# Routed slots: the token transpose moves from TensorE and PSUM to an SBUF DMA transpose from slot 4 on

A Trainium2 kernel in raw Bass, reviewed for correctness before it was run.

## The reference

~~~python
import numpy as np
import jax
import jax.numpy as jnp
def _softmax(x, axis=-1):
    return jax.nn.softmax(x, axis=axis)
def _gelu(x):
    return jax.nn.gelu(x, approximate=True)
def _silu(x):
    return jax.nn.silu(x)
def _sigmoid(x):
    return jax.nn.sigmoid(x)
def _layernorm(x, axis=-1, eps=1e-05):
    m = jnp.mean(x, axis=axis, keepdims=True)
    v = jnp.var(x, axis=axis, keepdims=True)
    return (x - m) / jnp.sqrt(v + eps)
def _scatter_add(tgt, idx, src, axis=0):
    return tgt.at[idx].add(src)
def _segment_sum(src, seg, n):
    return jax.ops.segment_sum(src, seg, n)
kernel_name = 'mk_xattn_ffn_d1_seqx_r4_061976'
def setup_inputs(seed: int=0):
    np.random.seed(seed)
    _w = jnp.asarray
    def _rec_inputs():
        import jax
        import jax.numpy as jnp
        _rk = jax.random.key(seed)
        x = 7.22e-05 + 1 * jax.random.normal(jax.random.fold_in(_rk, 1), (8, 256, 512), jnp.float32)
        _lenS = 256 - jax.random.randint(jax.random.fold_in(_rk, 7), (8,), 0, max(1, 256 // 4) + 1, jnp.int32)
        _lenS2 = 256 - jax.random.randint(jax.random.fold_in(_rk, 8), (8,), 0, max(1, 256 // 4) + 1, jnp.int32)
        _ctx_2048P = jax.random.normal(jax.random.fold_in(_rk, 11), (8, 16, 512), jnp.float32)
        _ctx_2048c = jax.random.dirichlet(jax.random.fold_in(_rk, 511), 0.3 * jnp.ones((16,), jnp.float32), (8, 256))
        _ctx_2048t = jnp.einsum('bsk,bkd->bsd', _ctx_2048c, _ctx_2048P)
        _ctx_2048t = _ctx_2048t * jax.lax.rsqrt(jnp.mean(jnp.square(_ctx_2048t)) + 1e-12) * 0.953939
        ctx_2048 = 4.13588e-05 + 0.999923 * (_ctx_2048t + 0.3 * jax.random.normal(jax.random.fold_in(_rk, 611), (8, 256, 512), jnp.float32))
        return (x, ctx_2048)
    x, ctx_2048 = _rec_inputs()
    def _L0_xattn_setup():
        import jax, jax.numpy as jnp
        import numpy as np
        import math
        EMBED = 512
        HEADS = 32
        GROUPS = 8
        GROUP_HEADS = HEADS // GROUPS
        HEAD_DIM = EMBED // HEADS
        B, S = (4, 256)
        key = jax.random.key(seed)
        ks = jax.random.split(key, 8)
        sc = 0.02
        return {'q': jax.random.normal(ks[0], (B, S, EMBED), jnp.float32), 'k': jax.random.normal(ks[1], (B, S, EMBED), jnp.float32), 'v': jax.random.normal(ks[2], (B, S, EMBED), jnp.float32), 'Wq': jax.random.normal(ks[3], (EMBED, EMBED), jnp.float32) * sc, 'Wk': jax.random.normal(ks[4], (GROUPS * HEAD_DIM, EMBED), jnp.float32) * sc, 'Wv': jax.random.normal(ks[5], (GROUPS * HEAD_DIM, EMBED), jnp.float32) * sc, 'Wfc': jax.random.normal(ks[6], (EMBED, EMBED), jnp.float32) * sc, 'bfc': jnp.zeros((EMBED,), jnp.float32)}
    _L0_xattn_all = _L0_xattn_setup()
    _L0_xattn_in = {k: v for k, v in _L0_xattn_all.items() if k in ('Wq', 'Wk', 'Wv', 'Wfc', 'bfc')}
    del _L0_xattn_all
    def _L0_ffn_setup():
        import jax, jax.numpy as jnp
        import numpy as np
        N_EXPERTS = 8
        TOP_K = 2
        N_GROUP = 4
        TOPK_GROUP = 2
        ROUTED_SCALE = 1.0
        def _group_limited_topk(scores):
            T, N = scores.shape
            E = N // N_GROUP
            group_scores = scores.reshape(T, N_GROUP, E).max(axis=-1)
            _, gidx = jax.lax.top_k(group_scores, TOPK_GROUP)
            gmask = jax.nn.one_hot(gidx, N_GROUP, dtype=scores.dtype).sum(1)
            smask = jnp.repeat(gmask, E, axis=1)
            masked = jnp.where(smask > 0, scores, jnp.zeros((), scores.dtype))
            topk_w, topk_i = jax.lax.top_k(masked, TOP_K)
            return (topk_w, topk_i)
        key = jax.random.key(seed)
        ks = jax.random.split(key, 8)
        B, S, H, F, FS, N = (2, 256, 512, 352, 704, N_EXPERTS)
        std = jnp.float32(0.02)
        return {'hidden_states': jax.random.normal(ks[0], (B, S, H), jnp.float32), 'gate_weight': jax.random.normal(ks[1], (N, H), jnp.float32) * std, 'gate_w': jax.random.normal(ks[2], (N, F, H), jnp.float32) * std, 'up_w': jax.random.normal(ks[3], (N, F, H), jnp.float32) * std, 'down_w': jax.random.normal(ks[4], (N, H, F), jnp.float32) * std, 'sh_gate_w': jax.random.normal(ks[5], (FS, H), jnp.float32) * std, 'sh_up_w': jax.random.normal(ks[6], (FS, H), jnp.float32) * std, 'sh_down_w': jax.random.normal(ks[7], (H, FS), jnp.float32) * std}
    _L0_ffn_all = _L0_ffn_setup()
    _L0_ffn_in = {k: v for k, v in _L0_ffn_all.items() if k in ('gate_weight', 'gate_w', 'up_w', 'down_w', 'sh_gate_w', 'sh_up_w', 'sh_down_w')}
    del _L0_ffn_all
    return {'x': x, 'ctx_2048': ctx_2048, 'L0_xattn_Wq': _L0_xattn_in['Wq'], 'L0_xattn_Wk': _L0_xattn_in['Wk'], 'L0_xattn_Wv': _L0_xattn_in['Wv'], 'L0_xattn_Wfc': _L0_xattn_in['Wfc'], 'L0_xattn_bfc': _L0_xattn_in['bfc'], 'L0_ffn_gate_weight': _L0_ffn_in['gate_weight'], 'L0_ffn_gate_w': _L0_ffn_in['gate_w'], 'L0_ffn_up_w': _L0_ffn_in['up_w'], 'L0_ffn_down_w': _L0_ffn_in['down_w'], 'L0_ffn_sh_gate_w': _L0_ffn_in['sh_gate_w'], 'L0_ffn_sh_up_w': _L0_ffn_in['sh_up_w'], 'L0_ffn_sh_down_w': _L0_ffn_in['sh_down_w']}
def reference(x, ctx_2048, L0_xattn_Wq, L0_xattn_Wk, L0_xattn_Wv, L0_xattn_Wfc, L0_xattn_bfc, L0_ffn_gate_weight, L0_ffn_gate_w, L0_ffn_up_w, L0_ffn_down_w, L0_ffn_sh_gate_w, L0_ffn_sh_up_w, L0_ffn_sh_down_w):
    import jax
    import jax.numpy as jnp
    def _L0_xattn_ref(q, k, v, Wq, Wk, Wv, Wfc, bfc):
        import jax, jax.numpy as jnp
        import numpy as np
        import math
        EMBED = 512
        HEADS = 32
        GROUPS = 8
        GROUP_HEADS = HEADS // GROUPS
        HEAD_DIM = EMBED // HEADS
        B, S = (4, 256)
        N, S_, _ = q.shape
        qh = (q @ Wq.T).reshape(N, S_, HEADS, HEAD_DIM).transpose(0, 2, 1, 3)
        kh = (k @ Wk.T).reshape(N, S_, GROUPS, HEAD_DIM).transpose(0, 2, 1, 3)
        vh = (v @ Wv.T).reshape(N, S_, GROUPS, HEAD_DIM).transpose(0, 2, 1, 3)
        kh = jnp.repeat(kh, GROUP_HEADS, axis=1)
        vh = jnp.repeat(vh, GROUP_HEADS, axis=1)
        score = jnp.einsum('bhqd,bhkd->bhqk', qh, kh) / math.sqrt(HEAD_DIM)
        attn = jax.nn.softmax(score, axis=-1)
        out = jnp.einsum('bhqk,bhkd->bhqd', attn, vh)
        out = out.transpose(0, 2, 1, 3).reshape(N, S_, EMBED)
        return out @ Wfc.T + bfc
    def _L0_ffn_ref(hidden_states, gate_weight, gate_w, up_w, down_w, sh_gate_w, sh_up_w, sh_down_w):
        import jax, jax.numpy as jnp
        import numpy as np
        N_EXPERTS = 8
        TOP_K = 2
        N_GROUP = 4
        TOPK_GROUP = 2
        ROUTED_SCALE = 1.0
        def _group_limited_topk(scores):
            T, N = scores.shape
            E = N // N_GROUP
            group_scores = scores.reshape(T, N_GROUP, E).max(axis=-1)
            _, gidx = jax.lax.top_k(group_scores, TOPK_GROUP)
            gmask = jax.nn.one_hot(gidx, N_GROUP, dtype=scores.dtype).sum(1)
            smask = jnp.repeat(gmask, E, axis=1)
            masked = jnp.where(smask > 0, scores, jnp.zeros((), scores.dtype))
            topk_w, topk_i = jax.lax.top_k(masked, TOP_K)
            return (topk_w, topk_i)
        B, S, H = hidden_states.shape
        h = hidden_states.reshape(-1, H)
        logits = h.astype(jnp.float32) @ gate_weight.astype(jnp.float32).T
        scores = jax.nn.softmax(logits, axis=-1)
        topk_w, topk_i = _group_limited_topk(scores)
        topk_w = (topk_w * ROUTED_SCALE).astype(h.dtype)
        wmat = (jax.nn.one_hot(topk_i, N_EXPERTS, dtype=topk_w.dtype) * topk_w[..., None]).sum(axis=1)
        g = jnp.einsum('th,nfh->ntf', h, gate_w)
        u = jnp.einsum('th,nfh->ntf', h, up_w)
        e = jnp.einsum('ntf,nhf->nth', jax.nn.silu(g) * u, down_w)
        routed = jnp.einsum('nth,tn->th', e, wmat)
        sg = h @ sh_gate_w.T
        su = h @ sh_up_w.T
        shared = jax.nn.silu(sg) * su @ sh_down_w.T
        return (routed + shared).reshape(B, S, H)
    x = x + _L0_xattn_ref(_layernorm(x, axis=-1), ctx_2048, ctx_2048, L0_xattn_Wq, L0_xattn_Wk, L0_xattn_Wv, L0_xattn_Wfc, L0_xattn_bfc)
    x = x + _L0_ffn_ref(_layernorm(x, axis=-1), L0_ffn_gate_weight, L0_ffn_gate_w, L0_ffn_up_w, L0_ffn_down_w, L0_ffn_sh_gate_w, L0_ffn_sh_up_w, L0_ffn_sh_down_w)
    return x
_drawn_inputs = setup_inputs
def setup_inputs(seed=0):
    import zlib
    import numpy as np
    out = dict(_drawn_inputs(seed))
    spreads = {'L0_xattn_bfc': (0.0, 0.1)}
    factors = {'L0_xattn_Wq': 7.54,
     'L0_xattn_Wk': 7.594,
     'L0_ffn_gate_weight': 5.648,
     'L0_ffn_gate_w': 4.899,
     'L0_ffn_up_w': 4.799,
     'L0_ffn_down_w': 4.803,
     'L0_ffn_sh_gate_w': 4.299,
     'L0_ffn_sh_up_w': 4.216,
     'L0_ffn_sh_down_w': 4.208}
    for name, (base, spread) in spreads.items():
        noise = np.random.default_rng([zlib.crc32(name.encode()), seed]).standard_normal(out[name].shape)
        drawn = base * np.exp(spread * noise) if base else spread * noise
        out[name] = jnp.asarray(drawn.astype(out[name].dtype))
    for name, factor in factors.items():
        out[name] = (out[name] * factor).astype(out[name].dtype)
    return out
~~~

## The kernel before

This version passed the check below.

Parts that the change does not touch are left out, as marked.

~~~python
from contextlib import ExitStack
import concourse.bass as bass
from concourse import mybir
F32 = mybir.dt.float32
BF16 = mybir.dt.bfloat16
I32 = mybir.dt.int32
F16 = mybir.dt.float16
ALU = mybir.AluOpType
ACT = mybir.ActivationFunctionType
AX = mybir.AxisListType
P = 128
D = 512
KD = D // P
BATCH, SEQ = 8, 256
T = BATCH * SEQ
TILES = T // P
HEADS, GROUPS, HD = 32, 8, 16
HPG = HEADS // GROUPS
SCALE = HD ** -0.5
EPS = 1e-5
NE, F = 8, 352
SH = 2
FT = [(0, 128), (128, 128), (256, 96)]
GU_W = KD * 2 * F
HALF = GU_W // 2
CUTS = 2 * (NE + SH)
X_SCALE = 1024.0
TOP_EXP = 14
NF = len(FT)
FP = NF * P
DN_W = NF * D
ROOT_BITS = float(0x5F3759DF + (15 << 23))
SLOTS = 2 * T // P + NE - 1
BLOCKS, BT = 4, 512
TPB = BT // P
KQ = 1 + KD
PARTS_Q = (0, 0, 1)
PARTS_K = (0, 1, 0)
STACK = len(PARTS_Q) * HD
ROWS = STACK + 2
SIDES, SIDE = 2, P // 2
MG, HH, UB = 2, 2, BT // SEQ
UG = MG * UB
UNITS = BLOCKS * KD
NM = 2 * SIDES * MG * HH * UB
XT_BANKS = (6, 7, 1, 2)
Q_BANKS = ((1, 2, 3, 4),) * 3 + ((2, 3, 4, 2),)
ONE = 2.0 ** 15
Q_CUT = 2.0 ** -20
K_TOP = 11
FILLS = 4
VW = 32
FREE = 16
HELD = 5
CUTS_P2 = CUTS - 2 * HELD
EARLY = TILES // 2
CUT_W = 8
PA, PB, PC = SH * EARLY, SLOTS, SH * (TILES - EARLY)
def build(nc, x, ctxT, wqT, wkvT, wfcT, bfc, gwT, wgu, wdn, out):
    def dram(name, shape, dt=F32):
        return nc.dram_tensor(name, shape, dt, kind="Internal").ap()
# ... lines 62 to 74 left out
    with ExitStack() as ctx:
        def sb(name, shape, dt=F32):
            return ctx.enter_context(nc.sbuf_tensor("sb_" + name, shape, dt))
        def sem(name):
            return ctx.enter_context(nc.semaphore(name))
        psum = ctx.enter_context(nc.psum_tensor("psum", [P, 8 * 512], F32))
# ... lines 81 to 197 left out
        mvs = [mv[:], small(400, 2 * TPB).rearrange("p (a c) -> p a c", c=2)]
        rstds, warm = [rstd[:], small(408, TPB)], small(416, TPB)
        wq_squares = small(420, 2)
        WQ = BLOCKS
        w_max_first = small(136 + P, P)[0:NE + SH]
        nm = [rows[0:NM, 4 * D + s * P:4 * D + (s + 1) * P].bitcast(F16)
              .rearrange("p (s t) -> p s t", s=2) for s in range(2)]
        MXT = 2 * P
        res_in, x2_sb, xn2_sb = [row(0), row(1)], [row(2), row(3)], [row(4), row(5)]
        lnT = [row(6), row(7)]
        xb_sb = lnT
        ln16 = [zero_row[:].bitcast(F16), ln16_sb[:].bitcast(F16)]
        w_max_rows = row(6)[0:NE + SH, 0:P]
        tok_in, xT, mid, late = [row(0), row(1)], [row(2), row(3)], [row(4), row(5)], [row(6), row(7)]
        slot_in = late
        first_xT = [a.bitcast(F16) for a in a_in]
        xT = [x.bitcast(F16) for x in xT]
        late_xT = [x.bitcast(F16) for x in tok_in]
        gather_1, gather_2, res_out = [[words((4 * j + q) * D, D) for q in range(4)] for j in range(3)]
        cmp_a = rows[:, 4 * D:6 * D]
        cmp_b = rows[:, 6 * D:8 * D]
        h_sb = [sb(f"h{i}", [P, FP]) for i in range(2)]
        h16 = [h[:].bitcast(F16).rearrange("p (s f) -> p s f", s=2) for h in h_sb]
        silu_out = [h[:].rearrange("p (s f) -> p s f", s=2)[:, :, 0:F // 2] for h in h_sb]
        def two_parts(bank_):
            return bank_[:, 0:F].rearrange("p (s f) -> p s f", s=2)
        hT = [sb(f"hT{i}", [P, 2, NF, P], F16) for i in range(2)]
        route = sb("route", [P, 3, TILES, NE])
        logits, score, pos = route[:, 0], route[:, 1], route[:, 2]
        tile_inv = route[:].rearrange("p a t e -> p (a t e)")[:, 0:(SLOTS + 1) * NE]
        wsel = sb("wsel", [P, TILES, NE])
        sel = sb("sel", [P, TILES, NE])
        run_a = sb("run_a", [P, TILES, NE])
        run_b = sb("run_b", [P, TILES, NE])
        t_tile = sb("t_tile", [P, 4, TILES])
        gmax = sb("gmax", [P, TILES, NE // 2])
        grank = sb("grank", [P, TILES, NE // 2])
# ... lines 235 to 290 left out
        x2_done, ln2_done = sem("x2_done"), sem("ln2_done")
        lnt_ready, lnt_evac, gate_ready, gate_evac = sem("lnt_ready"), sem("lnt_evac"), sem("gate_ready"), sem("gate_evac")
        x2_stored = [sem(f"x2_stored{s}") for s in range(2)]
        xn2_stored = [sem(f"xn2_stored{s}") for s in range(2)]
        lnt_stored = [sem(f"lnt_stored{s}") for s in range(2)]
        max_ld = [sem(f"max_ld{s}") for s in range(4)]
        half_max_done, w_max_done, w_max_t, w_max_b0, w_max_b, w_max_tt, scale_done = (
            sem("half_max_done"), sem("w_max_done"), sem("w_max_t"), sem("w_max_b0"), sem("w_max_b"), sem("w_max_tt"), sem("scale_done"))
        gu_ld = [sem(f"gu_ld{s}") for s in range(3)]
        gu_first, gu_scaled, gu_cut, gu_cut_v = sem("gu_first"), sem("gu_scaled"), sem("gu_cut"), sem("gu_cut_v")
        ln16_done, xt_first = sem("ln16_done"), sem("xt_first")
        soft_in, soft_exp, sel_done, pre_ready, slots_done, offs_done = (
            sem("soft_in"), sem("soft_exp"), sem("sel_done"), sem("pre_ready"), sem("slots_done"), sem("offs_done"))
        wq_ld, NM_SEEN = nm_in[0:2], (16, 16, 0, 0)
        wq_squared, SOFT_SEEN = soft_in, 2
        iotas, hot_ready, table_ready, toks_done = sem("iotas"), sem("hot_ready"), sem("table_ready"), sem("toks_done")
        dn_ld_last, FC_SEEN = w_fc, 48
        x2_ld, sx_ld, MAX_SEEN = max_ld[0:2], max_ld[2:4], 16 * CUTS // 4
        base_st = [sem(f"base_st{s}") for s in range(2)]
        g_ready, u_ready, sil_done = sem("g_ready"), sem("u_ready"), sem("sil_done")
        dn_done, y_evac = sem("dn_done"), sem("y_evac")
        slot_ld = [sem(f"slot_ld{s}") for s in range(2)]
        xt_ready, xt_evac = sem("xt_ready"), sem("xt_evac")
        y_st = [sem(f"y_st{s}") for s in range(2)]
        lx_ld, LX_SEEN = c_ld, (16, 32)
        cx2_ld, CX2_SEEN = c_first, 32
        gat_ld = [sem(f"gat_ld{q}") for q in range(4)]
        out_done = sem("out_done")
        out_st, OUT_SEEN = x_ld + [w_q], (32, 16, 16, 0)
        B0, C0 = PA, PA + PB
        GU_BANKS = [(0, 1), (2, 3)]
        Y_BANKS = [4, 5]
        XT_BANK = 7
        TOTAL = PA + PB + PC
        def shared_inv(c):
            return w_inv[:, NE + c:NE + c + 1]
        block = ctx.enter_context(nc.Block())
        @block.sync
        def _(sp):
            def load_ctx(n):
                s = n % 2
                if n >= 2:
                    sp.wait_ge(v_ready, n - 1)
                if n == 0:
                    for k in range(KD):
                        sp.dma_start(wkv_sb[:, k, :], wkvT[:, k, :]).then_inc(c_first[k], 16)
                        sp.dma_start(cxT[s][:, k, :], ctxT[n, :, k, :]).then_inc(c_first[k], 16)
                else:
                    sp.dma_start(cxT[s], ctxT[n]).then_inc(c_ld[s], 16)
            def load_x_block(n):
                if n >= 3:
# ... lines 342 to 386 left out
            for n in range(BLOCKS):
# ... lines 388 to 391 left out
                for l in range(KQ):
# ... lines 393 to 395 left out
                    if (n, l) in first_units:
                        if n == 1:
                            for b in range(3):
                                sp.wait_ge(parts_st[b], FREE + 16 * len(range(b, KQ, 3)))
                            sp.wait_ge(kones, 2 * 4)
                        load_unit(0, first_units[n, l])
            for b in range(3):
                sp.wait_ge(parts_st[b], FREE + 16 * len(range(b, BLOCKS * KQ, 3)))
            sp.wait_ge(kq_ready, KQ * BLOCKS)
            def nm_rows(v):
# ... lines 406 to 423 left out
            def load_attn(b, s):
                sp.dma_start(a_in[s], attn_dram[bass.ds(b * 2 + s, 1)].rearrange("o p d -> (o p) d")).then_inc(a_ld[s], 16)
            def load_res_rows(b, s):
                sp.dma_start(res_in[s], xb_dram[bass.ds(b * 2 + s, 1)].rearrange("o p d -> (o p) d")).then_inc(r_ld[s], 16)
            for u in range(12, 16):
                if u + 2 < UNITS:
# ... lines 430 to 464 left out
            for t in range(2):
# ... lines 466 to 469 left out
                store_xn2(t, t)
            def token_tile(i, s, more=True):
                if more:
                    sp.wait_ge(ota_ready, i * 2 + (s + 2))
# ... lines 474 to 478 left out
            LAST_PAIR = TILES // 2 - 2
# ... lines 480 to 484 left out
            for t in range(TILES - 2, TILES):
# ... lines 486 to 488 left out
                sp.wait_ge(lnt_stored[t % 2], FREE + 16)
                sp.dma_start(first_xT[t % 2], xnT_dram[t % 2]).then_inc(sx_ld[t % 2], 16)
                store_xn2(t, t % 2)
            for t in range(TILES - 2, TILES):
# ... lines 493 to 497 left out
            def load_shared(t, s):
                sp.dma_start(xT[s], tile_of(xnT_dram, t)).then_inc(sx_ld[s], 16)
            def load_res_x2(t, s):
                sp.dma_start(tok_in[s], tile_of(x2_dram, t)).then_inc(x2_ld[s], 16)
            def store_base(t, s):
                sp.wait_ge(y_evac, 2 * t + 2)
                sp.dma_start(tile_of(x2_dram, t), tok_in[s]).then_inc(base_st[s], 16)
            for t in range(2):
                load_res_x2(t, t)
                load_shared(t + 2, t)
            def h_rows(w):
# ... lines 509 to 512 left out
                sp.dma_start(hT[s][:].rearrange("p a j t -> p (a j) t"), h_sb[s][:].bitcast(F16),
                             transpose=True).then_inc(hT_ld[s], 16)
            for w in range(B0):
                t, c = w // 2, w % 2
                if c == 1 and 2 <= t < EARLY - 2:
                    sp.wait_ge(u_ready, w + 1)
                    load_shared(t + 2, t % 2)
                if w >= 4 and c == 0:
# ... lines 521 to 531 left out
                if w == 5:
                    sp.wait_ge(u_ready, 4)
                if w in (5, 6):
                    load_down(w)
                if w == 2 * (EARLY - 3) + 1:
                    sp.wait_ge(table_ready, 1)
                    load_down(NE - 1)
                if w >= 5 and c == 1 and t < EARLY:
                    sp.wait_ge(base_st[t % 2], 16 * ((t - 2) // 2 + 1))
                    load_res_x2(t, t % 2)
            def load_late(m, s):
                sp.dma_start(late_xT[s], tile_of(xnT_dram, m + EARLY)).then_inc(lx_ld[s], 16)
            def store_slots(n, s):
                sp.wait_ge(y_evac, B0 + 1 + n)
                sp.dma_start(tile_of(slot_y_tiles, n), mid[s]).then_inc(y_st[s], 16)
            def load_res(t, q):
                sp.dma_start(res_out[q], tile_of(x2_dram, t)).then_inc(cx2_ld[q], 16)
            def store_out(t, done, q):
                sp.wait_ge(out_done, done + 1)
                sp.dma_start(tile_of(out_tiles, t), gather_2[q]).then_inc(out_st[q], 16)
            for w in range(B0, C0):
                if w == B0:
                    store_base(EARLY - 2, 0)
                h_rows(w)
                if w == B0 + 1:
                    store_base(EARLY - 1, 1)
                if w == B0 + 2:
                    for s in range(2):
                        sp.wait_ge(base_st[s], 16 * EARLY // 2)
                        load_late(s, s)
                if w >= B0 + 2:
                    store_slots(w - B0 - 2, w % 2)
            def store_pair(m, side):
                store_out(m + side * EARLY, 2 * m + side, 2 * (m % 2) + side)
            def load_pair(m, side):
                load_res(m + side * EARLY, 2 * (m % 2) + side)
            for w in range(C0, TOTAL):
                m, c = (w - C0) // 2, (w - C0) % 2
                if c == 0 and m >= 2:
                    store_pair(m - 2, 1)
                    load_pair(m, 1)
                if c == 1 and m + 2 < EARLY:
                    sp.wait_ge(u_ready, w + 1)
                    load_late(m + 2, m % 2)
                if c == 1 and m >= 1:
                    store_pair(m - 1, 0)
                    if m + 1 < EARLY:
                        load_pair(m + 1, 0)
                h_rows(w)
                if m == 0:
                    store_slots(w - B0 - 2, w % 2)
# ... lines 583 to 589 left out
            for q in range(4):
                sp.wait_ge(out_st[q], OUT_SEEN[q] + 16 * EARLY // 2)
        @block.gpsimd
        def _(pool):
# ... lines 594 to 607 left out
            nc.gpsimd.iota(iota_f[:], [[1, SLOTS + 1]], base=0, channel_multiplier=0,
                           allow_small_or_imprecise_dtypes=True).then_inc(pstep, 1)
            pool.wait_ge(pstep, 5)
            nc.gpsimd.engine_nop().then_inc(consts, 1)
# ... lines 612 to 621 left out
            for n in range(2, BLOCKS):
                pool.wait_ge(ln_scales, n - 1)
                for a in range(TPB):
                    nc.gpsimd.tensor_scalar(x_in[n % 3][:, a, :], x_in[n % 3][:, a, :], mvs[n % 2][:, a, 0:1],
                                            rstds[n % 2][:, a:a + 1], ALU.subtract, ALU.mult).then_inc(ln_pool, 1)
            cut_order = list(range(2 * HELD, CUTS)) + list(range(2 * HELD))
            def load_cut(c):
# ... lines 629 to 634 left out
            def scale_weights(c):
                stage, scale = scaled_weights(c)
                pool.wait_ge(gu_first, c + 1)
                nc.gpsimd.tensor_tensor(stage, stage, scale.broadcast_to([P, HALF]), ALU.mult).then_inc(gu_scaled, 1)
            def pool_cuts(c):
                return c + 1 if c < CUTS_P2 else CUTS_P2 + (c - CUTS_P2) // 2 + 1
            def second_part(c):
                stage, _ = scaled_weights(c)
                high, low = cut_place(cut_order[c])
                pool.wait_ge(gu_scaled, pool_cuts(c))
                nc.gpsimd.tensor_tensor(low, stage, high, ALU.subtract).then_inc(gu_cut, 1)
                pool.wait_ge(gu_cut, pool_cuts(c))
            def cut_weights(c):
                stage, scale = scaled_weights(c)
                high, _ = cut_place(cut_order[c])
                pool.wait_ge(gu_ld[c % 2], 16 * (c // 2 + 1))
                nc.gpsimd.tensor_tensor(high, stage, scale.broadcast_to([P, HALF]), ALU.mult).then_inc(gu_first, 1)
                scale_weights(c)
                second_part(c)
# ... lines 654 to 657 left out
            for b in range(3):
                pool.wait_ge(parts_st[b], FREE + 16 * len(range(b, BLOCKS * KQ, 3)))
            for c in range(2):
                load_cut(c)
# ... lines 662 to 706 left out
            nc.gpsimd.iota(lane_iota, [[1, P]], base=0, channel_multiplier=0,
                           allow_small_or_imprecise_dtypes=True).then_inc(iotas, 1)
            nc.gpsimd.iota(tok_id, [[P, TILES]], base=0, channel_multiplier=1,
                           allow_small_or_imprecise_dtypes=True).then_inc(iotas, 1)
            def gather_slot(m):
                if m >= 2:
                    pool.wait_ge(xt_ready, m - 1)
                nc.gpsimd.indirect_dma_start(
                    out=slot_in[m % 2], out_offset=None, in_=xn2_rows,
                    in_offset=bass.IndirectOffsetOnAxis(ap=slot_tok[:, m:m + 1], axis=0)).then_inc(slot_ld[m % 2], 16)
            pool.wait_ge(toks_done, 1)
            for s in range(2):
# ... lines 719 to 723 left out
            for q in range(2 * EARLY):
# ... lines 725 to 727 left out
                elif q > 0:
                    pool.wait_ge(u_ready, C0 + 2 + q)
                for to, idx in ((gather_1[buf], p1_i), (gather_2[buf], p2_i)):
                    nc.gpsimd.indirect_dma_start(
                        out=to, out_offset=None, in_=slot_y,
                        in_offset=bass.IndirectOffsetOnAxis(ap=idx[:, t:t + 1], axis=0)).then_inc(gat_ld[buf], 16)
        @block.scalar
        def _(act):
# ... lines 736 to 739 left out
            def cut_first(n, l):
# ... lines 741 to 745 left out
                nc.scalar.activation(parts[par][:, 0, :], bank[Q_BANKS[n][l - 1] if l else 0], ACT.Copy,
                                     scale=(kq_scale[:, n:n + 1] if l == 0 else Q_CUT)).then_inc(part1, 1)
            def std_block(n):
                act.wait_ge(var_done, n + 1)
# ... lines 750 to 759 left out
            def xT_first(n, a):
                act.wait_ge(xT_ready, n * TPB + a + 1)
                nc.scalar.activation(xnT[n % 2][:, 0, :, a * P:(a + 1) * P],
                                     bank[XT_BANKS[a]].rearrange("p (k t) -> p k t", k=KD), ACT.Copy,
                                     scale=X_SCALE).then_inc(xT_high, 1)
            def wq_first(m):
                cols = slice(m * P, (m + 1) * P)
                nc.scalar.activation(wq16[:, 0, :, cols], wq_sb[:, :, cols], ACT.Copy,
                                     scale=kq_scale[:, WQ:WQ + 1]).then_inc(wq_high, 1)
            def v_out(n):
                act.wait_ge(v_ready, n + 1)
# ... lines 771 to 779 left out
            SQUARES = ((1, 1, 1, 1, 1), (2, 2, 0, 1, 0), (2, 1, 1, 1, 0), (2, 1, 1, 1, 0))
# ... lines 781 to 817 left out
            for G in range(UNITS * UG):
                n = G // (UG * KD)
                for f in range(FILLS):
# ... lines 821 to 824 left out
                    nc.scalar.activation(probs[G % 2][:, kt, pair * 512:(pair + 1) * 512], bank[4 + f % 2], ACT.Exp,
                                         scale=exp_scale[:, n:n + 1]).then_inc(exp_done, 1)
                if G > 0:
                    attn_out(G - 1)
# ... lines 829 to 837 left out
            def gate_out(t, s):
                act.wait_ge(gate_ready, t + 1)
                nc.scalar.copy(logits[:, bass.ds(t, 1), :], bank[6 + s][:, 0:NE].unsqueeze(1)).then_inc(gate_evac, 1)
            def std2(t):
                act.wait_ge(var_done, t + (BLOCKS + 1))
# ... lines 843 to 854 left out
            def first_part(h):
                act.wait_ge(gu_ld[h % 3], (16 * CUTS_P2 // 2 if h % 3 < 2 else 0) + h // 3 * 16 + 16)
                nc.scalar.activation(cut_place(h)[0], stage_p3[h % 3], ACT.Copy,
                                     scale=w_scale[:, h // 2:h // 2 + 1]).then_inc(gu_first, 1)
            for t in range(2, TILES):
                lnt_out(t - 2, t % 2, t // 2 - 1)
# ... lines 861 to 872 left out
            def silu(w, par, n, inv):
                act.wait_ge(g_ready, w + 1)
                if not (isinstance(w, int) and w < 2):
                    act.wait_ge(hT_ld[par], n * 16)
                nc.scalar.activation(silu_out[par], two_parts(bank[GU_BANKS[par][0]]), ACT.Silu, scale=inv).then_inc(sil_done, 1)
            def square(w, par):
                act.wait_ge(h_raw, w + 1)
                nc.scalar.activation(bank[GU_BANKS[par][0]][:, 0:F], bank[GU_BANKS[par][1]][:, 0:F], ACT.Square,
                                     accum_out=h_sum[:, par:par + 1]).then_inc(h_square, 1)
            def hidden_high(w, par):
                act.wait_ge(h_factor, w + 1)
                nc.scalar.activation(h16[par][:, 0, 0:F], bank[GU_BANKS[par][1]][:, 0:F], ACT.Copy,
                                     scale=h_scale[:, par:par + 1]).then_inc(h_high, 1)
            def cut_down(e):
                if e == 0:
# ... lines 888 to 894 left out
                dn_first(e, [dn_raw(e + 1)] if e < NE - 1 else [zero_row[:], ln16_sb[:], dn_tail[:]])
            def unit(w, par, n, inv, between=None):
                silu(w, par, n, inv)
                if between is not None:
                    between()
                square(w, par)
                hidden_high(w, par)
            gate_out(TILES - 3, 1)
            lnt_out(TILES - 2, 0, TILES // 2 - 1)
            silu(0, 0, 0, shared_inv(0))
            gate_out(TILES - 2, 0)
            square(0, 0)
            hidden_high(0, 0)
            lnt_out(TILES - 1, 1, TILES // 2 - 1)
            silu(1, 1, 0, shared_inv(1))
            gate_out(TILES - 1, 1)
            square(1, 1)
            hidden_high(1, 1)
            act.wait_ge(soft_in, 1 + SOFT_SEEN)
            nc.scalar.activation(score, score, ACT.Exp).then_inc(soft_exp, 1)
            assert TOTAL % 2 == 1 and B0 % 2 == 0 and C0 % 2 == 1
            for w in range(2, B0):
                unit(w, w % 2, w // 2, shared_inv(w % 2), None if w < CUT_W else lambda: cut_down(w - CUT_W))
            with act.Fori(B0 // 2, C0 // 2) as i:
                for par in range(2):
                    unit(i * 2 + par, par, i, inv_now[:, par, 0:1])
            unit(C0 - 1, 0, C0 // 2, inv_now[:, 0, 0:1])
            with act.Fori(C0 // 2, (TOTAL - 1) // 2) as i:
                for par in range(2):
                    unit(i * 2 + (par + 1), 1 - par, i + par, shared_inv(par))
        @block.tensor
        def _(pe):
            def project_k(n):
                if n > 0:
                    pe.wait_ge(rest_done, n * KQ + 1)
                    pe.wait_ge(c_ld[n % 2], 16 * ((n + 1) // 2))
                for k in range(KD):
                    if n == 0:
                        pe.wait_ge(c_first[k], 32)
                    mm = nc.tensor.matmul(bank[0], wkv_sb[:, k, 0:P], cxT[n % 2][:, k, :], start=(k == 0), stop=(k == KD - 1))
                mm.then_inc(kq_ready, 1)
            def project_v(n, a):
                for k in range(KD):
                    mm = nc.tensor.matmul(bank[5][:, a * P:(a + 1) * P], cxT[n % 2][:, k, a * P:(a + 1) * P],
                                          wkv_sb[:, k, P:2 * P], start=(k == 0), stop=(k == KD - 1))
# ... lines 940 to 978 left out
            def unit_ready(v, s, n):
                pe.wait_ge(st_ld[s], (n + 1) * (16 * 2 * SIDES * len(PARTS_Q)))
            def max_transpose(v, par, to):
                pe.wait_ge(max_done, v * (2 * UG) + 2 * UG)
# ... lines 983 to 1113 left out
            LAST = UNITS * UG - 1
# ... lines 1115 to 1212 left out
            def early_up(t, s, n, c):
                if c == 0:
                    pe.wait_ge(sx_ld[s], n * 16 + (16 + MAX_SEEN))
                gate_up(t * 2 + c, c, first_xT[s] if isinstance(t, int) and t < 2 else xT[s], shared_gu(c))
            def early_down(t, c):
# ... lines 1218 to 1234 left out
            def count_tokens():
                pe.wait_ge(sel_done, 1)
                flat = sel[:].rearrange("p t e -> p (t e)")
                nc.tensor.matmul(bank[XT_BANK][:, 0:P], tri[:], flat, start=True, stop=True)
                nc.tensor.matmul(bank[XT_BANK][:, P:2 * P], ones[:], flat, start=True, stop=True).then_inc(pre_ready, 1)
            def fill_table():
                pe.wait_ge(hot_ready, 1)
# ... lines 1242 to 1249 left out
                early_down(t - 1, 0)
                early_up(t, s, n, 1)
                if second is not None:
                    second()
                early_down(t - 1, 1)
            early_tile(2, 0, 1, first=count_tokens)
            early_tile(3, 1, 1)
            early_tile(4, 0, 2)
            early_tile(5, 1, 2, first=fill_table)
            early_tile(EARLY - 2, 0, EARLY // 2 - 1)
            def slot_transpose(m, s, n):
                pe.wait_ge(slot_ld[s], n * 16 + 16)
                if not (isinstance(m, int) and m == 0):
                    pe.wait_ge(xt_evac, m)
                for k in range(KD):
                    tr = nc.tensor.transpose(bank[XT_BANK][:, k * P:(k + 1) * P], slot_in[s][:, k * P:(k + 1) * P],
                                             ident[:])
                tr.then_inc(xt_ready, 1)
            def slot_up(m, s):
                pe.wait_ge(xt_evac, m + 1)
                gate_up(m + B0, s, xT[s], routed_gu(m))
            def slot_down(m, s, n):
                down(m + B0, s, n + B0 // 2, routed_dn(m))
            early_tile(EARLY - 1, 1, EARLY // 2 - 1, first=lambda: slot_transpose(0, 0, 0),
                       second=lambda: slot_transpose(1, 1, 0))
            pe.wait_ge(offs_done, 1)
            pe.wait_ge(gu_cut, CUTS - HELD)
            pe.wait_ge(gu_cut_v, HELD)
            slot_up(0, 0)
            early_down(EARLY - 1, 0)
            slot_transpose(2, 0, 1)
            slot_up(1, 1)
            early_down(EARLY - 1, 1)
            pe.wait_ge(dn_cut, SH + NE)
            with pe.Fori(0, (SLOTS - 3) // 2) as i:
                for r in range(2):
                    m = i * 2 + (2 + r)
                    slot_transpose(m + 1, 1 - r, i + (1 + r))
                    slot_up(m, r)
                    slot_down(i * 2 + r, r, i)
            assert SLOTS % 2 == 1
            slot_up(SLOTS - 1, 0)
            slot_down(SLOTS - 3, 0, (SLOTS - 3) // 2)
            def late_up(m, s, n, c):
                if c == 0:
                    pe.wait_ge(lx_ld[s], n * 16 + (16 + LX_SEEN[s]))
                gate_up(m * 2 + (C0 + c), (C0 + c) % 2, late_xT[s], shared_gu(c))
            def late_down(m, c):
                down(m * 2 + (C0 + c), (C0 + c) % 2, m + (C0 + c) // 2, shared_dn(c))
            late_up(0, 0, 0, 0)
            slot_down(SLOTS - 2, 1, (SLOTS - 2) // 2)
            late_up(0, 0, 0, 1)
            slot_down(SLOTS - 1, 0, (SLOTS - 1) // 2)
            late_up(1, 1, 0, 0)
            late_down(0, 0)
            late_up(1, 1, 0, 1)
            late_down(0, 1)
            with pe.Fori(1, (TILES - EARLY) // 2) as i:
                for r in range(2):
                    m = i * 2 + r
# ... lines 1310 to 1316 left out
        def _(dve):
# ... lines 1318 to 1344 left out
            def norm_block(n):
# ... lines 1346 to 1360 left out
                for a in range(TPB):
                    nc.vector.tensor_scalar(x_in[s][:, a, :], x_in[s][:, a, :], mean_var[:, a, 0:1], scale[:, a:a + 1],
                                            ALU.subtract, ALU.mult).then_inc(ln_done, 1)
            def reduce(v, par, j, qt, banks=(0, 2)):
                dve.wait_ge(max_ready, v * (2 * UG) + (2 * j + qt + 1))
# ... lines 1366 to 1370 left out
            def k_top(n):
                dve.wait_ge(kq_ready, KQ * n + 1)
                nc.vector.tensor_reduce(kq_max[:, n:n + 1], bank[0], AX.X, ALU.max,
                                        apply_absolute_value=True).then_inc(kq_max_done, 1)
            def top_of_all(i, at):
                dve.wait_ge(kq_t, i + 1)
# ... lines 1377 to 1396 left out
            def cut_rest(n, l):
                par = (KQ * n + l) % 3
                dve.wait_ge(part1, n * KQ + l + 1)
                nc.vector.scalar_tensor_tensor(parts[par][:, 1, :], bank[Q_BANKS[n][l - 1] if l else 0], kq_scale[:, n:n + 1] if l == 0 else Q_CUT,
                                               parts[par][:, 0, :], ALU.mult, ALU.subtract).then_inc(rest_done, 1)
            def xT_rest(n, a):
                dve.wait_ge(xT_high, n * TPB + a + 1)
                here = slice(a * P, (a + 1) * P)
                nc.vector.scalar_tensor_tensor(xnT[n % 2][:, 1, :, here], bank[XT_BANKS[a]].rearrange("p (k t) -> p k t", k=KD),
                                               X_SCALE, xnT[n % 2][:, 0, :, here], ALU.mult, ALU.subtract).then_inc(xT_free, 1)
            def neg_max_part(v, par, at=7):
                dve.wait_ge(mxt_ready, v + 1)
# ... lines 1409 to 1413 left out
                nc.vector.scalar_tensor_tensor(nm[par][:, 1, :], bank[at][0:NM, MXT:MXT + P], -1.0 / ONE, nm[par][:, 0, :],
                                               ALU.mult, ALU.subtract).then_inc(nm_done, 1)
            def wq_rest(m):
                cols = slice(m * P, (m + 1) * P)
                dve.wait_ge(wq_high, m + 1)
                nc.vector.scalar_tensor_tensor(wq16[:, 1, :, cols], wq_sb[:, :, cols], kq_scale[:, WQ:WQ + 1],
                                               wq16[:, 0, :, cols], ALU.mult, ALU.subtract).then_inc(wq_low, 1)
            norm_block(0)
            for n in range(BLOCKS):
# ... lines 1423 to 1480 left out
            def dn_abs_max(i):
                dve.wait_ge(ring_ld[i % 3], 16 * (i // 3 + 1))
                nc.vector.tensor_reduce(dn_max[:, i:i + 1], dn_raw(i % 3), AX.X, ALU.max,
                                        apply_absolute_value=True).then_inc(dn_max_done, 1)
            assert CUTS == KQ * BLOCKS
            link = chain(links)
            def expert_scales():
# ... lines 1488 to 1492 left out
                nc.vector.tensor_scalar(w_inv_i[:], w_exp[:], float((TOP_EXP + 10) << 23), None,
                                        ALU.subtract).then_inc(scale_done, 1)
            for G in range(UNITS * UG):
                u, j = G // UG, G % UG
# ... lines 1497 to 1609 left out
            GR = NE // 2
# ... lines 1611 to 1723 left out
            def token_table():
                dve.wait_ge(table_ready, 1)
                nc.vector.tensor_copy(slot_tok[:], bank[XT_BANK][:, 2 * P:2 * P + SLOTS]).then_inc(toks_done, 1)
            def dn_second(e, pieces):
                dve.wait_ge(dn_high, SH + e + 1)
# ... lines 1729 to 1733 left out
            def early_sum(w):
                t, c = w // 2, w % 2
                if c == 0:
                    dve.wait_ge(x2_ld[t % 2], t // 2 * 16 + 16 + MAX_SEEN)
                else:
                    dve.wait_ge(y_evac, w)
# ... lines 1740 to 1815 left out
            slot_offsets()
            def slot_evac(m, s):
                dve.wait_ge(xt_ready, m + 1)
                dve.wait_ge(u_ready, B0 - 2 if isinstance(m, int) and m == 0 else m + (B0 - 1))
                nc.vector.tensor_scalar(xT[s][:, 0:D], bank[XT_BANK][:], X_SCALE, None, ALU.mult).then_inc(xt_first, 1)
                dve.wait_ge(xt_first, m + 1)
                nc.vector.scalar_tensor_tensor(xT[s][:, D:2 * D], bank[XT_BANK][:], X_SCALE, xT[s][:, 0:D],
                                               ALU.mult, ALU.subtract)
                nc.vector.tensor_copy(inv_now[:, s:s + 1, :], inv_slot[:, bass.ds(m, 1), :]).then_inc(xt_evac, 1)
            def slot_result(m, s, n):
                dve.wait_ge(dn_done, m + (B0 + 1))
                dve.wait_ge(y_factor, m + (B0 + 1))
                dve.wait_ge(y_st[s], n * 16 + FREE)
                nc.vector.tensor_scalar(mid[s], bank[Y_BANKS[s]][:], y_scale[:, s:s + 1], None, ALU.mult).then_inc(y_evac, 1)
            def slot_unit(m, s):
                hidden(m + B0, s, inv_now[:, s, 0:1])
                hidden_factor(m + B0, s)
                hidden_low(m + B0, s)
            def slot_factor(m, s):
                down_factor(m + B0, s, inv_now[:, s, 1:2], s, m + (B0 - 1))
            early_hidden(B0 - 2)
            dn_second(NE - 2, [dn_raw(NE - 1)])
            early_low(B0 - 2)
            slot_evac(0, 0)
            early_hidden(B0 - 1)
            dn_second(NE - 1, [zero_row[:], ln16_sb[:], dn_tail[:]])
            early_low(B0 - 1)
            slot_evac(1, 1)
            early_sum(B0 - 3)
            slot_unit(0, 0)
            early_sum(B0 - 2)
            slot_factor(0, 0)
            slot_evac(2, 0)
            slot_unit(1, 1)
            early_sum(B0 - 1)
            slot_factor(1, 1)
            with dve.Fori(0, (SLOTS - 3) // 2) as i:
                for r in range(2):
                    m = i * 2 + (2 + r)
                    slot_evac(m + 1, 1 - r)
                    slot_unit(m, r)
                    slot_result(i * 2 + r, r, i)
                    slot_factor(m, r)
            m = SLOTS - 1
            slot_unit(m, 0)
            slot_result(m - 2, 0, (m - 2) // 2)
            slot_factor(m, 0)
            def early_out(m, q, n, base_):
                dve.wait_ge(cx2_ld[q], n * 16 + (16 + CX2_SEEN))
                dve.wait_ge(gat_ld[q], n * 32 + 32)
                dve_link = chain(base_)
                dve_link(nc.vector.scalar_tensor_tensor(res_out[q], gather_1[q], w1[:, bass.ds(m, 1)], res_out[q],
                                                        ALU.mult, ALU.add))
                nc.vector.scalar_tensor_tensor(gather_2[q], gather_2[q], w2[:, bass.ds(m, 1)], res_out[q],
                                               ALU.mult, ALU.add).then_inc(out_done, 1)
            def late_sum(m, c, q, n):
                if c == 0:
                    dve.wait_ge(cx2_ld[q], n * 16 + (16 + CX2_SEEN))
                else:
                    dve.wait_ge(y_evac, m * 2 + (C0 + 1))
                add_down(m * 2 + (C0 + c), (C0 + c) % 2, (C0 + c) % 2, res_out[q])
            def late_out(m, q, n, base_):
                dve.wait_ge(y_evac, m * 2 + (C0 + 2))
                dve.wait_ge(gat_ld[q], n * 32 + 32)
                dve_link = chain(base_)
# ... lines 1881 to 1953 left out
def kernel(x, ctx_2048, L0_xattn_Wq, L0_xattn_Wk, L0_xattn_Wv, L0_xattn_Wfc, L0_xattn_bfc, L0_ffn_gate_weight,
# ... lines 1955 to 1963 left out
    args = [nc.dram_tensor(k, v.shape, mybir.dt.from_np(v.dtype), kind="ExternalInput").ap() for k, v in arrays.items()]
    out = nc.dram_tensor("out", (T, D), F32, kind="ExternalOutput").ap()
# ... lines 1966 to 1969 left out
~~~

## The change

Slots 0 to 3 still go through TensorE transposes and `slot_evac`. From slot 4 on, ScalarE and VectorE split the gathered rows into fp16 high and low parts in `x16`, and the sync queue transposes both parts straight into `xT`. This takes four fp32 transposes per slot off TensorE and the PSUM evacuation off VectorE. The existing semaphores `xt_ready`, `xt_first`, `xt_evac` and `sx_ld` carry the new hand-offs, with their counts continued.

~~~diff
--- before.py
+++ after.py
@@ -212,8 +212,9 @@
         slot_in = late
         first_xT = [a.bitcast(F16) for a in a_in]
         xT = [x.bitcast(F16) for x in xT]
         late_xT = [x.bitcast(F16) for x in tok_in]
+        x16 = late_xT
         gather_1, gather_2, res_out = [[words((4 * j + q) * D, D) for q in range(4)] for j in range(3)]
         cmp_a = rows[:, 4 * D:6 * D]
         cmp_b = rows[:, 6 * D:8 * D]
         h_sb = [sb(f"h{i}", [P, FP]) for i in range(2)]
@@ -305,8 +306,9 @@
         wq_squared, SOFT_SEEN = soft_in, 2
         iotas, hot_ready, table_ready, toks_done = sem("iotas"), sem("hot_ready"), sem("table_ready"), sem("toks_done")
         dn_ld_last, FC_SEEN = w_fc, 48
         x2_ld, sx_ld, MAX_SEEN = max_ld[0:2], max_ld[2:4], 16 * CUTS // 4
+        SX_SEEN = MAX_SEEN + 16 * EARLY // 2
         base_st = [sem(f"base_st{s}") for s in range(2)]
         g_ready, u_ready, sil_done = sem("g_ready"), sem("u_ready"), sem("sil_done")
         dn_done, y_evac = sem("dn_done"), sem("y_evac")
         slot_ld = [sem(f"slot_ld{s}") for s in range(2)]
@@ -319,9 +321,9 @@
         out_st, OUT_SEEN = x_ld + [w_q], (32, 16, 16, 0)
         B0, C0 = PA, PA + PB
         GU_BANKS = [(0, 1), (2, 3)]
         Y_BANKS = [4, 5]
-        XT_BANK = 7
+        XT_BANK, FIRST_ROWS = 7, 4
         TOTAL = PA + PB + PC
         def shared_inv(c):
             return w_inv[:, NE + c:NE + c + 1]
         block = ctx.enter_context(nc.Block())
@@ -548,20 +550,27 @@
                 sp.dma_start(res_out[q], tile_of(x2_dram, t)).then_inc(cx2_ld[q], 16)
             def store_out(t, done, q):
                 sp.wait_ge(out_done, done + 1)
                 sp.dma_start(tile_of(out_tiles, t), gather_2[q]).then_inc(out_st[q], 16)
+            def slot_rows(m, s):
+                sp.wait_ge(xt_ready, m + 1)
+                sp.wait_ge(u_ready, B0 + m - 1)
+                sp.dma_start(xT[s].rearrange("p (k t) -> p k t", t=P), x16[s], transpose=True).then_inc(sx_ld[s], 16)
             for w in range(B0, C0):
                 if w == B0:
                     store_base(EARLY - 2, 0)
                 h_rows(w)
                 if w == B0 + 1:
                     store_base(EARLY - 1, 1)
-                if w == B0 + 2:
-                    for s in range(2):
-                        sp.wait_ge(base_st[s], 16 * EARLY // 2)
-                        load_late(s, s)
                 if w >= B0 + 2:
                     store_slots(w - B0 - 2, w % 2)
+                m = w - B0 + 3
+                if FIRST_ROWS <= m < SLOTS:
+                    slot_rows(m, m % 2)
+                if m == SLOTS + 1:
+                    for s in range(2):
+                        sp.wait_ge(sx_ld[s], SX_SEEN + 16 * len(range(FIRST_ROWS + s, SLOTS, 2)))
+                        load_late(s, s)
             def store_pair(m, side):
                 store_out(m + side * EARLY, 2 * m + side, 2 * (m % 2) + side)
             def load_pair(m, side):
                 load_res(m + side * EARLY, 2 * (m % 2) + side)
@@ -914,12 +923,30 @@
             nc.scalar.activation(score, score, ACT.Exp).then_inc(soft_exp, 1)
             assert TOTAL % 2 == 1 and B0 % 2 == 0 and C0 % 2 == 1
             for w in range(2, B0):
                 unit(w, w % 2, w // 2, shared_inv(w % 2), None if w < CUT_W else lambda: cut_down(w - CUT_W))
-            with act.Fori(B0 // 2, C0 // 2) as i:
-                for par in range(2):
-                    unit(i * 2 + par, par, i, inv_now[:, par, 0:1])
-            unit(C0 - 1, 0, C0 // 2, inv_now[:, 0, 0:1])
+            def routed_unit(j, par, n):
+                unit(j + B0, par, n, inv_now[:, par, 0:1])
+            def x_high(m, s, n, seen):
+                act.wait_ge(slot_ld[s], n * 16 + 16)
+                if seen is not None:
+                    act.wait_ge(sx_ld[s], seen)
+                nc.scalar.activation(x16[s][:, 0:D], slot_in[s], ACT.Copy, scale=X_SCALE).then_inc(xt_first, 1)
+            routed_unit(0, 0, B0 // 2)
+            for j in range(1, 3):
+                routed_unit(j, j % 2, (B0 + j) // 2)
+                m = j + 3
+                act.wait_ge(base_st[m % 2], 16 * EARLY // 2)
+                x_high(m, m % 2, m // 2, None)
+            with act.Fori(0, (SLOTS - 7) // 2) as i:
+                for r in range(2):
+                    routed_unit(i * 2 + (3 + r), 1 - r, i + (B0 // 2 + 1 + r))
+                    x_high(i * 2 + (6 + r), r, i + 3, i * 16 + (SX_SEEN + 16))
+            m = SLOTS - 1
+            routed_unit(m - 3, 1, (B0 + m - 3) // 2)
+            x_high(m, 0, m // 2, SX_SEEN + 16 * ((m - FIRST_ROWS) // 2))
+            for j in range(SLOTS - 3, SLOTS):
+                routed_unit(j, j % 2, (B0 + j) // 2)
             with act.Fori(C0 // 2, (TOTAL - 1) // 2) as i:
                 for par in range(2):
                     unit(i * 2 + (par + 1), 1 - par, i + par, shared_inv(par))
         @block.tensor
@@ -1264,10 +1291,12 @@
                 for k in range(KD):
                     tr = nc.tensor.transpose(bank[XT_BANK][:, k * P:(k + 1) * P], slot_in[s][:, k * P:(k + 1) * P],
                                              ident[:])
                 tr.then_inc(xt_ready, 1)
-            def slot_up(m, s):
+            def slot_up(m, s, n=None):
                 pe.wait_ge(xt_evac, m + 1)
+                if n is not None:
+                    pe.wait_ge(sx_ld[s], n * 16 + (16 + SX_SEEN))
                 gate_up(m + B0, s, xT[s], routed_gu(m))
             def slot_down(m, s, n):
                 down(m + B0, s, n + B0 // 2, routed_dn(m))
             early_tile(EARLY - 1, 1, EARLY // 2 - 1, first=lambda: slot_transpose(0, 0, 0),
@@ -1280,16 +1309,19 @@
             slot_transpose(2, 0, 1)
             slot_up(1, 1)
             early_down(EARLY - 1, 1)
             pe.wait_ge(dn_cut, SH + NE)
-            with pe.Fori(0, (SLOTS - 3) // 2) as i:
+            slot_transpose(3, 1, 1)
+            slot_up(2, 0)
+            slot_down(0, 0, 0)
+            slot_up(3, 1)
+            slot_down(1, 1, 0)
+            with pe.Fori(0, (SLOTS - 5) // 2) as i:
                 for r in range(2):
-                    m = i * 2 + (2 + r)
-                    slot_transpose(m + 1, 1 - r, i + (1 + r))
-                    slot_up(m, r)
-                    slot_down(i * 2 + r, r, i)
+                    slot_up(i * 2 + (4 + r), r, i)
+                    slot_down(i * 2 + (2 + r), r, i + 1)
             assert SLOTS % 2 == 1
-            slot_up(SLOTS - 1, 0)
+            slot_up(SLOTS - 1, 0, (SLOTS - 5) // 2)
             slot_down(SLOTS - 3, 0, (SLOTS - 3) // 2)
             def late_up(m, s, n, c):
                 if c == 0:
                     pe.wait_ge(lx_ld[s], n * 16 + (16 + LX_SEEN[s]))
@@ -1844,23 +1876,40 @@
             early_sum(B0 - 3)
             slot_unit(0, 0)
             early_sum(B0 - 2)
             slot_factor(0, 0)
+            def slot_inv(m, s):
+                dve.wait_ge(y_factor, m + (B0 - 1))
+                nc.vector.tensor_copy(inv_now[:, s:s + 1, :], inv_slot[:, bass.ds(m, 1), :]).then_inc(xt_evac, 1)
+            def x_low(m, s):
+                dve.wait_ge(xt_first, m + 1)
+                nc.vector.scalar_tensor_tensor(x16[s][:, D:2 * D], slot_in[s], X_SCALE, x16[s][:, 0:D],
+                                               ALU.mult, ALU.subtract).then_inc(xt_ready, 1)
             slot_evac(2, 0)
             slot_unit(1, 1)
             early_sum(B0 - 1)
             slot_factor(1, 1)
-            with dve.Fori(0, (SLOTS - 3) // 2) as i:
+            slot_evac(3, 1)
+            x_low(4, 0)
+            slot_unit(2, 0)
+            slot_result(0, 0, 0)
+            slot_factor(2, 0)
+            x_low(5, 1)
+            with dve.Fori(0, (SLOTS - 7) // 2) as i:
                 for r in range(2):
-                    m = i * 2 + (2 + r)
-                    slot_evac(m + 1, 1 - r)
-                    slot_unit(m, r)
-                    slot_result(i * 2 + r, r, i)
-                    slot_factor(m, r)
-            m = SLOTS - 1
-            slot_unit(m, 0)
-            slot_result(m - 2, 0, (m - 2) // 2)
-            slot_factor(m, 0)
+                    slot_inv(i * 2 + (4 + r), r)
+                    slot_unit(i * 2 + (3 + r), 1 - r)
+                    slot_result(i * 2 + (1 + r), 1 - r, i + r)
+                    slot_factor(i * 2 + (3 + r), 1 - r)
+                    x_low(i * 2 + (6 + r), r)
+            for m in range(SLOTS - 4, SLOTS):
+                if m + 1 < SLOTS:
+                    slot_inv(m + 1, (m + 1) % 2)
+                slot_unit(m, m % 2)
+                slot_result(m - 2, m % 2, (m - 2) // 2)
+                slot_factor(m, m % 2)
+                if m + 3 < SLOTS:
+                    x_low(m + 3, (m + 3) % 2)
             def early_out(m, q, n, base_):
                 dve.wait_ge(cx2_ld[q], n * 16 + (16 + CX2_SEEN))
                 dve.wait_ge(gat_ld[q], n * 32 + 32)
                 dve_link = chain(base_)
~~~

## The check

The check is the build for the chip, then a run in the instruction-level simulator with its race detector on. The run must end, and the outputs must be finite and agree with the reference within bounds. The ways it can end:

A. it passes
B. a data race: two accesses to the same memory (SBUF, PSUM or DRAM) that nothing orders, a PSUM bank conflict among them
C. a semaphore race: a wait that different increments can meet, or an increment or clear that is not ordered with a wait and can change what the wait sees
D. deadlock or hang: instructions wait on each other for ever, whether the build finds the cycle, the simulator stops, or the run times out
E. NaN or inf turns up in an output or on the way
F. wrong values: finite, but they differ from the reference by more than the check allows
G. a read of memory that was never written or still holds another tile's data, or an access out of bounds
H. the build refuses the kernel: no space, an operand or instruction that the hardware rules do not allow, or a check of the builder such as low-precision accumulation
I. the chip stops the program with an error

## The review, before the run

Constants: SLOTS = 39, B0 = 16, C0 = 55, EARLY = 8, MAX_SEEN = 80, SX_SEEN = 80 + 64 = 144.

**Checked and found safe**
- `sx_ld[s]` base: five max loads and four shared tiles give 80 + 64 = 144.
- Slot 4 brings `sx_ld[0]` to 160. `slot_up(4, 0, 0)` and `x_high(6)` both wait for 160. Slot 38 is the 18th even transpose, and `n = 17` gives 432.
- `slot_rows(m)` waits for `u_ready` ≥ m+15, so `slot_up(m-2)` has finished with `xT[s]`. Its `xt_ready` ≥ m+1 means `x_low(m)` is done.
- `x16` reuse: `x_high(4)` and `x_high(5)` wait for `base_st` = 64. Later calls wait for the transpose of slot m-2. `load_late` waits for 18 or 17 transposes at w = 53.
- `slot_in` reuse: `gather_slot(m)` waits for `xt_ready` ≥ m-1. `x_low` follows `x_high` and raises it.
- `xt_ready` has two producers, but `slot_evac(3)` waits for 4 before `x_low(4)` adds the fifth. They are ordered.
- Trip counts: VectorE loops 16 times, then slots 35–38. ScalarE loops 16 times, then 35–38. TensorE loops 17 times, then 38. Parities and `n` match.
- `inv_now`: `slot_inv(m)` waits for `y_factor` ≥ m+15, which is `slot_factor(m-2)`.
- Deadlock: `slot_rows(4)` needs `x_low(4)` and `slot_up(2)`, neither of which needs `h_rows(18)`. The late load needs `slot_result(35)`, which comes before any late unit. No cycle found.
- Layout: the transpose gives `xT[p, k*128+t]`, high chunks 0–3 and low chunks 4–7, as `slot_evac` did. The form copies the `hT` transpose. All DMA transposes visible here issue from SP, so they are one stream.
- Numerics: same X_SCALE, same fp16 split.

**Least trusted: `xt_first` around slot 3**
It used to have one producer, VectorE's `slot_evac`, which uses it as a same-engine fence. The first `tensor_scalar` writes `xT[s][:, 0:D]` and raises it. Then `dve.wait_ge(xt_first, m + 1)` guards the `scalar_tensor_tensor` that reads that half. Now ScalarE's `x_high` raises the same semaphore.

`x_high(4)` follows `routed_unit(1, ...)`. Its own waits are `slot_ld[0]` ≥ 48 and `base_st[0]` ≥ 64.
- The gather of slot 4 needs only `xt_ready` ≥ 3, the transpose of slot 2.
- The base store of tile 6 needs `y_evac` ≥ 14, reached before `slot_unit(0, 0)`.
- `routed_unit(1)` needs VectorE only up to the `hidden_factor` inside `slot_unit(1, 1)`.

After that point VectorE still has `hidden_low`, `early_sum(B0-1)`, `slot_factor(1, 1)` and only then `slot_evac(3, 1)`. No wait puts `x_high(4)` after `slot_evac(3)`.

With slots 0–2 counted, `xt_first` is 3. If `x_high(4)` comes first, it becomes 4, and `slot_evac(3)`'s wait for 4 passes without its own `tensor_scalar` having completed. Either increment can meet that wait. The low half of slot 3 may then be computed from stale bytes in `xT[1]`. The Trainium skill's page "VectorE: DVE Perf Modes" says a same-engine read after write is not safe without a semaphore, so the fence is not decorative.

The neighbouring waits are sound. `slot_evac(2)` precedes `slot_unit(1)`, so it is ordered before `x_high(4)`. `x_low(4)` waits for 5, and `x_high(5)` needs `slot_unit(2)`, which follows `x_low(4)`. Only the changeover at slot 3 is open. A separate semaphore for `x_high`, or a wait on `xt_evac` ≥ 4 before `x_high(4)`, would close it.

The race detector should name the ambiguous wait. It could instead report the unordered write and read of `xT[1]`.

A 0.12, B 0.17, C 0.61, D 0.03, E 0.01, F 0.02, G 0.01, H 0.02, I 0.01

Forecast: C

## The result

The version failed with a semaphore race.

~~~text
SemaphoreRace: DVE (I-9874) waits for semaphore $225 xt_first >= 4, which can be met by Activation (I-2959) (incremented it to 4) and also by DVE (I-9872) (incremented it to 5): on hardware the wait may pass after either.
~~~

## The repair

A later version passed the same check. Against the failing version:

~~~diff
--- before.py
+++ after.py
@@ -293,19 +293,19 @@
         lnt_ready, lnt_evac, gate_ready, gate_evac = sem("lnt_ready"), sem("lnt_evac"), sem("gate_ready"), sem("gate_evac")
         x2_stored = [sem(f"x2_stored{s}") for s in range(2)]
         xn2_stored = [sem(f"xn2_stored{s}") for s in range(2)]
         lnt_stored = [sem(f"lnt_stored{s}") for s in range(2)]
         max_ld = [sem(f"max_ld{s}") for s in range(4)]
         half_max_done, w_max_done, w_max_t, w_max_b0, w_max_b, w_max_tt, scale_done = (
             sem("half_max_done"), sem("w_max_done"), sem("w_max_t"), sem("w_max_b0"), sem("w_max_b"), sem("w_max_tt"), sem("scale_done"))
         gu_ld = [sem(f"gu_ld{s}") for s in range(3)]
         gu_first, gu_scaled, gu_cut, gu_cut_v = sem("gu_first"), sem("gu_scaled"), sem("gu_cut"), sem("gu_cut_v")
-        ln16_done, xt_first = sem("ln16_done"), sem("xt_first")
+        ln16_done, xt_first, x_cut_high = sem("ln16_done"), sem("xt_first"), sem("x_cut_high")
         soft_in, soft_exp, sel_done, pre_ready, slots_done, offs_done = (
             sem("soft_in"), sem("soft_exp"), sem("sel_done"), sem("pre_ready"), sem("slots_done"), sem("offs_done"))
         wq_ld, NM_SEEN = nm_in[0:2], (16, 16, 0, 0)
         wq_squared, SOFT_SEEN = soft_in, 2
         iotas, hot_ready, table_ready, toks_done = sem("iotas"), sem("hot_ready"), sem("table_ready"), sem("toks_done")
         dn_ld_last, FC_SEEN = w_fc, 48
         x2_ld, sx_ld, MAX_SEEN = max_ld[0:2], max_ld[2:4], 16 * CUTS // 4
         SX_SEEN = MAX_SEEN + 16 * EARLY // 2
         base_st = [sem(f"base_st{s}") for s in range(2)]
@@ -924,19 +924,19 @@
             assert TOTAL % 2 == 1 and B0 % 2 == 0 and C0 % 2 == 1
             for w in range(2, B0):
                 unit(w, w % 2, w // 2, shared_inv(w % 2), None if w < CUT_W else lambda: cut_down(w - CUT_W))
             def routed_unit(j, par, n):
                 unit(j + B0, par, n, inv_now[:, par, 0:1])
             def x_high(m, s, n, seen):
                 act.wait_ge(slot_ld[s], n * 16 + 16)
                 if seen is not None:
                     act.wait_ge(sx_ld[s], seen)
-                nc.scalar.activation(x16[s][:, 0:D], slot_in[s], ACT.Copy, scale=X_SCALE).then_inc(xt_first, 1)
+                nc.scalar.activation(x16[s][:, 0:D], slot_in[s], ACT.Copy, scale=X_SCALE).then_inc(x_cut_high, 1)
             routed_unit(0, 0, B0 // 2)
             for j in range(1, 3):
                 routed_unit(j, j % 2, (B0 + j) // 2)
                 m = j + 3
                 act.wait_ge(base_st[m % 2], 16 * EARLY // 2)
                 x_high(m, m % 2, m // 2, None)
             with act.Fori(0, (SLOTS - 7) // 2) as i:
                 for r in range(2):
                     routed_unit(i * 2 + (3 + r), 1 - r, i + (B0 // 2 + 1 + r))
@@ -1875,19 +1875,19 @@
             slot_evac(1, 1)
             early_sum(B0 - 3)
             slot_unit(0, 0)
             early_sum(B0 - 2)
             slot_factor(0, 0)
             def slot_inv(m, s):
                 dve.wait_ge(y_factor, m + (B0 - 1))
                 nc.vector.tensor_copy(inv_now[:, s:s + 1, :], inv_slot[:, bass.ds(m, 1), :]).then_inc(xt_evac, 1)
             def x_low(m, s):
-                dve.wait_ge(xt_first, m + 1)
+                dve.wait_ge(x_cut_high, m + (1 - FIRST_ROWS))
                 nc.vector.scalar_tensor_tensor(x16[s][:, D:2 * D], slot_in[s], X_SCALE, x16[s][:, 0:D],
                                                ALU.mult, ALU.subtract).then_inc(xt_ready, 1)
             slot_evac(2, 0)
             slot_unit(1, 1)
             early_sum(B0 - 1)
             slot_factor(1, 1)
             slot_evac(3, 1)
             x_low(4, 0)
             slot_unit(2, 0)
~~~

## Which parts matter

Each of these was run through the same check:

- only the part of the repair at lines 302 to 302 (from `ln16_done, xt_first = sem("ln16_done"), sem("xt_first")`) of the failing version: failed with a semaphore race, as before
- the repair without its part at lines 933 to 933 (from `nc.scalar.activation(x16[s][:, 0:D], slot_in[s], ACT.Copy, scale=X_SCA`) of the failing version: failed with a semaphore race, as before
- the repair without its part at lines 1884 to 1884 (from `dve.wait_ge(xt_first, m + 1)`) of the failing version: deadlocked ("DeadlockException: Deadlock detected! / simulate(): machine quiescent with 9 timeline(s) still parked — deadlock: /   core 0 I-10454: parked on SemWait { wait: SyncWait { sync_type: semaphore, id: 247, ant_name: Some("xt_evac"), wait_mode: sem_ge_reg, wait_value: None, wait_reg: Some("PE_tmp_7162") }, receive_overhead_ns: 12 }")

## Why

**The fault.** One semaphore, `xt_first`, has two producers at the changeover from slot 3 to slot 4. In `slot_evac`, VectorE raises it with the `tensor_scalar` that writes `xT[s][:, 0:D]`. VectorE then waits on it before the `scalar_tensor_tensor` that reads that half: `dve.wait_ge(xt_first, m + 1)`. The change made ScalarE raise it too, in `x_high`: `nc.scalar.activation(x16[s][:, 0:D], slot_in[s], ACT.Copy, scale=X_SCALE).then_inc(xt_first, 1)`.

**The count.**
- `slot_evac(0)`, `(1)` and `(2)` bring the semaphore to 3.
- `slot_evac(3, 1)` waits for 4. No other wait shown asks for 4, because `x_low` starts at slot 4 and waits for 5. The tool's `xt_first >= 4` is therefore the fence inside `slot_evac(3, 1)`.
- The first ScalarE increment is `x_high(4)`. It follows `routed_unit(1, ...)` and waits only for `slot_ld[0]` and `base_st[0]`.
- `routed_unit(1)` needs VectorE only as far as the factor step of `slot_unit(1, 1)`. VectorE then still has `early_sum(B0-1)` and `slot_factor(1, 1)` before `slot_evac(3, 1)`.

Nothing orders `x_high(4)` against `slot_evac(3, 1)`. In the simulated run ScalarE came first ("incremented it to 4") and VectorE second ("incremented it to 5"). The wait for 4 could then pass on ScalarE's increment alone, before the `tensor_scalar` it is meant to await had completed.

**The repair.** Two lines work as a pair. `x_high` now raises a new semaphore, `x_cut_high`, and `x_low` waits on it with `m + (1 - FIRST_ROWS)`. That is 1 for slot 4 and 35 for slot 38, one for each `x_high` call. `xt_first` is left with one producer, so its waits for 1 to 4 again mean what `slot_evac` needs. This is a cure, because the fence is restored rather than hidden. The declaration is only a prerequisite.

**The runs of parts.**
- The declaration alone still raced.
- Without the `x_high` line, ScalarE still raises `xt_first`, and the same race is reported. Moving `x_low`'s wait therefore does nothing for the race.
- Without the `x_low` line, the run deadlocks. In VectorE's order, `slot_evac(3, 1)` comes first, then `x_low(4, 0)`, then the loop whose first call is `slot_inv(4)`. `xt_first` now stops at 4, so `x_low(4, 0)` waits for 5 for ever. `slot_inv(4)`, which would bring `xt_evac` to 5, stands behind it. TensorE has passed its unrolled `slot_up` calls, and its loop's first `slot_up`, for slot 4, waits for that 5. The tool shows a PE register wait on `xt_evac`. The value 5 and the slot come from the count, not from the message.

**Not settled.** No run shows whether the checker would also have reported a data race on `xT[1]`, or whether slot 3's values came out wrong in the simulator. Making `x_high(4)` wait for `xt_evac` ≥ 4 instead should also order the two increments, but this was not run.

## On a chip

Harm is plausible on a chip: if ScalarE arrives first, slot 3's low half can be computed from stale fp16 words in `xT[1]`, giving finite wrong values for those tokens. This rests on the code and on the Trainium skill's page "VectorE: DVE Perf Modes", which reports stale reads by back-to-back VectorE instructions with no semaphore between them. Nothing shown measures it for this kernel.

## The review in hindsight

The forecast was right, and it named the exact wait. The deciding step was to ask who else raises a semaphore that VectorE had used as a private fence, and then to put numbers on it: "With slots 0–2 counted, `xt_first` is 3. If `x_high(4)` comes first, it becomes 4".

The review also listed the waits of `x_high(4)` itself and how far `routed_unit(1)` depends on VectorE. It found that this reaches only into `slot_unit(1, 1)`, several VectorE steps before `slot_evac(3, 1)`. The tool's message matches: Activation to 4, VectorE to 5.

It closed the neighbours as well. `xt_ready` also has two producers, yet `slot_evac(3)` waits for 4 before `x_low(4)` adds the fifth. The first repair it suggested, a separate semaphore for `x_high`, is what the later version uses. Its second, a wait on `xt_evac`, was not run. No real flaw shows.

## What to carry to other kernels

When a change gives an existing semaphore a second producer on another engine, list every old wait on it and check that each is still reachable only by the increment it was written for. Look hardest at the changeover, where the last increments of the old producer and the first of the new one can come in either order. A continued count that suits the new waits proves nothing about the old ones. A same-engine semaphore wait may be a needed fence: the Trainium skill's page "VectorE: DVE Perf Modes" reports stale reads on VectorE without one. When a hand-off moves to a new semaphore, move the increment and the wait together, since in the runs above moving only one left the race or deadlocked.
